# A change to a kernel

A Trainium2 kernel in raw Bass. Each change is traced through the code before it is run; then its result is given, and at the end why.

## The inputs

From the reference program:

~~~python
kernel_name = 'mk_dlrm_tower_d1_rec_r8_170c80'
~~~

The reference program's inputs, by name, type and shape:

~~~text
r_dense_t: float32 [512, 256]
ids: int32 [512, 26]
tbl_0: float32 [1250, 64]
tbl_1: float32 [12500, 64]
tbl_2: float32 [125000, 64]
tbl_3: float32 [12500, 64]
tbl_4: float32 [1250, 64]
tbl_5: float32 [1000, 64]
tbl_6: float32 [12500, 64]
tbl_7: float32 [1250, 64]
tbl_8: float32 [12500, 64]
tbl_9: float32 [125000, 64]
tbl_10: float32 [1000, 64]
tbl_11: float32 [1000, 64]
tbl_12: float32 [1250, 64]
tbl_13: float32 [12500, 64]
tbl_14: float32 [12500, 64]
tbl_15: float32 [12500, 64]
tbl_16: float32 [12500, 64]
tbl_17: float32 [1000, 64]
tbl_18: float32 [1000, 64]
tbl_19: float32 [1250, 64]
tbl_20: float32 [1000, 64]
tbl_21: float32 [125000, 64]
tbl_22: float32 [1000, 64]
tbl_23: float32 [1250, 64]
tbl_24: float32 [1000, 64]
tbl_25: float32 [1000, 64]
W_top1: float32 [768, 512]
b_top1: float32 [512]
W_top2: float32 [512, 256]
b_top2: float32 [256]
W_top3: float32 [256, 1]
L0_rec_Wd: float32 [128, 256]
L0_rec_gd: float32 [128]
L0_rec_bd: float32 [128]
L0_rec_Ws: float32 [128, 64]
L0_rec_gs: float32 [128]
L0_rec_bs: float32 [128]
L0_rec_Wsi: float32 [32, 26]
L0_rec_gsi: float32 [32]
L0_rec_bsi: float32 [32]
L0_rec_Wl: float32 [512, 528]
L0_rec_gl: float32 [512]
L0_rec_bl: float32 [512]
~~~

## The kernel

This version passes the check below. Lines that stand in the diff are not repeated here, as marked.

~~~python
from contextlib import ExitStack
import concourse.bass as bass
from concourse import mybir
F32 = mybir.dt.float32
I32 = mybir.dt.int32
ALU = mybir.AluOpType
ACT = mybir.ActivationFunctionType
AX = mybir.AxisListType.X
P = 128
BATCH, NSP, DSP = 512, 26, 64
E, PROJ = 128, 32
FLIN, FOUT = 512, 384
DENSE, H1, H2 = 256, 512, 256
EPS = 1e-5
GS = 4
ROWS = GS * NSP
UG = 4
US = UG * GS
UNITS = BATCH // US
BU = 8
BS = BU * US
BLOCKS = BATCH // BS
PAIRS = BATCH * NSP // P // 2
SLOTS = PAIRS // BLOCKS
# ... lines 25 to 30 stand in the diff
def pairs_until(m):
    return -(-(m * 2 * ROWS) // P)
def tower(nc, table, ids, small, rows, bs_rows, dense, wl, w1, w2, out):
    with ExitStack() as ctx:
        def sb(name, shape, dt=F32):
            return ctx.enter_context(nc.sbuf_tensor(name, shape, dt))
        def ps(name):
            return ctx.enter_context(nc.psum_tensor(name, [P, 512], F32))
        def sem(name):
            return ctx.enter_context(nc.semaphore(name))
        ids_sb = sb("ids_sb", [P, 2, 2 * PAIRS], I32)
        row_id = sb("row_id", [P, 2 * PAIRS], I32)
        small_sb = sb("small_sb", [P, SMALL[-1]])
        (wd_f, ws_sb, wsm_sb, wsi_sb, wsim_sb, gones_sb, eye_sb, cols_sb) = (
            small_sb[:, lo:hi] for lo, hi in zip(SMALL[:-1], SMALL[1:]))
        wd_sb = wd_f.rearrange("p (k e) -> p k e", k=KD)
        b1_c = cols_sb[:, 0:K1]
        b2_c = cols_sb[:, K1:K1 + K2]
        w3_c = cols_sb[:, K1 + K2:K1 + 2 * K2]
        gl_c = cols_sb[:, K1 + 2 * K2:K1 + 2 * K2 + KZ]
        bl_c = cols_sb[:, K1 + 2 * K2 + KZ:K1 + 2 * K2 + 2 * KZ]
        rows_sb = sb("rows_sb", [P, 3 * E + 2 * PROJ])
        gs_b, gd_b, bd_b = (rows_sb[:, n * E:(n + 1) * E] for n in range(3))
        gsi_b = rows_sb[:, 3 * E:3 * E + PROJ]
        bsi_b = rows_sb[:, 3 * E + PROJ:3 * E + 2 * PROJ]
        ones = sb("ones", [P, P])
        eps_c = sb("eps_c", [P, 1])
        means = sb("means", [P, 4])
        ws_c = sb("ws_c", [P, 2 * E])
        wsi_0 = sb("wsi_0", [ROWS, GS * PROJ])
# ... lines 61 to 67 stand in the diff
        xmv = sb("xmv", [P, 4, 2])
        xsd = sb("xsd", [P, 4])
        xr = sb("xr", [P, 4])
        xn = sb("xn", [P, 4, E])
        xg = sb("xg", [P, 4, E])
        xb = sb("xb", [P, 4, E])
        xT = sb("xT", [P, BATCH])
        g_sb = sb("g_sb", [P, SLOTS, P])
        sT = sb("sT", [P, SLOTS * P])
        square = sb("square", [P, 2, UG, E])
        ssA = sb("ssA", [P, 2, UG])
        sdA = sb("sdA", [P, 2, UG])
        rA = sb("rA", [P, 2, UG])
        y1 = sb("y1", [ROWS + 1, 2, UG, E])
        sqB = sb("sqB", [P, 2, US * PROJ])
# ... lines 83 to 90 stand in the diff
        rO = sb("rO", [P, BS])
        zn = sb("zn", [P, KZ, BS])
        zT = sb("zT", [P, KZ, BATCH])
        hd = sb("hd", [P, K1, BATCH])
        h1s = sb("h1s", [P, K1, BATCH])
        h1T = sb("h1T", [P, K1, BATCH])
        h2T = sb("h2T", [P, K2, BATCH])
        y_sb = sb("y_sb", [1, BATCH])
        psT, psZ = ps("psT"), ps("psZ")
        psS = psT[:, 2 * P:2 * P + BS]
# ... lines 101 to 137 stand in the diff
        def _(pool):
            pool.wait_ge(d_ids, 16)
            pool.tensor_tensor(row_id[:, :], ids_sb[:, 0, :], ids_sb[:, 1, :], ALU.add).then_inc(ids_added, 1)
            pool.wait_ge(ids_added, 1)
            for k in range(PAIRS):
                if k >= SLOTS:
                    pool.wait_ge(pair_transposed, k - SLOTS + 1)
                for h in range(2):
                    pool.indirect_dma_start(
                        g_sb[:, k % SLOTS, h * DSP:(h + 1) * DSP], None, table,
                        bass.IndirectOffsetOnAxis(row_id[:, 2 * k + h:2 * k + h + 1], 0),
                    ).then_inc(gathered[k % SLOTS], 16)
        @block.tensor
        def _(pe):
# ... lines 152 to 159 stand in the diff
            def project(u, m):
                pe.wait_ge(sT_ready, u + 1)
                if u >= 2:
                    pe.wait_ge(y1_ready, u - 1)
                for g in range(2):
                    mm = pe.matmul(psA[m % 2][0:ROWS, g * 2 * E:(g + 1) * 2 * E],
                                   sT[:, (2 * m + g) * ROWS:(2 * m + g + 1) * ROWS], ws_c[:, :],
                                   start=True, stop=True)
                mm.then_inc(A_done, 1)
            def mix(u, m):
                pe.wait_ge(y1_ready, u + 1)
                if u == 0:
                    pe.wait_ge(prep, WSI_C)
                    pe.wait_ge(d_bs, 16)
                if u >= 2:
                    pe.wait_ge(T_normed, u - 1)
                for g in range(UG):
                    mm = pe.matmul(psB[m % 2][:, g * P:(g + 1) * P], y1[:, m % 2, g, :], wsi_c[:, :],
# ... lines 178 to 197 stand in the diff
                    f, j = n // JQ, n % JQ
                    mm = pe.matmul(psW[b % 2][:, f * BS + s0:f * BS + s1], wl_sb[:, j, f * P:(f + 1) * P],
                                   Zt[:, b, j, s0:s1], start=(j == 0), stop=(j == JQ - 1))
                if hi == FC * JQ and s1 == BS:
                    mm.then_inc(W_done, 1)
            def linear_sums(b):
                pe.wait_ge(W_squared, b + 1)
                for f in range(FC):
# ... lines 206 to 284 stand in the diff
                    for f in range(K2):
                        mm = pe.matmul(psL[f][:, b0 * BS:b1 * BS], w2_sb[:, k, f * P:(f + 1) * P],
# ... lines 287 to 302 stand in the diff
                lo, hi = pairs_until(m), pairs_until(m + 1)
                act.wait_ge(pair_transposed, SLOTS * (u // BU) + hi)
                if u >= BU:
                    act.wait_ge(A_done, u - BU + 2)
                act.activation(sT[:, lo * P:hi * P], psT[:, 0:(hi - lo) * P], ACT.Copy).then_inc(sT_ready, 1)
            def squares_a(u, m):
                act.wait_ge(A_done, u + 1)
                for g in range(UG):
                    last = act.activation(square[0:ROWS, m % 2, g, :], psA[m % 2][0:ROWS, g * E:(g + 1) * E], ACT.Square,
                                          accum_out=ssA[0:ROWS, m % 2, g:g + 1])
                last.then_inc(A_summed, 1)
            def deviation_a(u, m):
                act.wait_ge(A_summed, u + 1)
                if u >= 2:
                    act.wait_ge(A_recip, u - 1)
                act.activation(sdA[0:ROWS, m % 2, :], ssA[0:ROWS, m % 2, :], ACT.Sqrt, bias=eps_c[0:ROWS, :],
                               scale=1.0 / E).then_inc(A_sd, 1)
            def squares_b(u, m):
                act.wait_ge(B_done, u + 1)
                if u >= 2:
                    act.wait_ge(B_summed, u - 1)
                act.activation(sqB[:, m % 2, :], psB[m % 2][:, :], ACT.Square).then_inc(B_squared, 1)
            def deviation_b(u, m):
                act.wait_ge(B_summed, u + 1)
                if u >= 2:
# ... lines 328 to 353 stand in the diff
                    act.wait_ge(W_summed, b)
                act.activation(sqO[:, :], psW[b % 2][:, :], ACT.Square).then_inc(W_squared, 1)
            def deviation_w(b):
                act.wait_ge(W_summed, b + 1)
                if b >= 1:
                    act.wait_ge(W_recip, b)
                act.activation(sdO[:, :], psS, ACT.Sqrt, bias=eps_c[:, :],
                               scale=1.0 / FLIN).then_inc(W_sd, 1)
            def scale_z(b):
                act.wait_ge(W_normed, b + 1)
                for k in range(KZ):
                    last = act.activation(zT[:, k, b * BS:(b + 1) * BS], zn[:, k, :], ACT.Identity,
# ... lines 366 to 432 stand in the diff
                dve.wait_ge(A_sd, u + 1)
                dve.reciprocal(rA[0:ROWS, m % 2, :], sdA[0:ROWS, m % 2, :]).then_inc(A_recip, 1)
            def norm_a(u, m):
                dve.wait_ge(A_recip, u + 1)
                if u >= 2:
                    dve.wait_ge(B_done, u - 1)
                for g in range(UG):
                    last = dve.scalar_tensor_tensor(
                        out=y1[0:ROWS, m % 2, g, :], in0=psA[m % 2][0:ROWS, g * E:(g + 1) * E],
                        scalar=rA[0:ROWS, m % 2, g:g + 1], in1=gs_b[0:ROWS, :], op0=ALU.mult, op1=ALU.mult)
                last.then_inc(y1_ready, 1)
            def sums_b(u, m):
                dve.wait_ge(B_squared, u + 1)
                dve.tensor_reduce(ssB[:, m % 2, :], sqB[:, m % 2, :].rearrange("p (s j) -> p s j", j=PROJ),
                                  AX, ALU.add).then_inc(B_summed, 1)
            def recip_b(u, m):
                dve.wait_ge(B_sd, u + 1)
                dve.reciprocal(rB[:, m % 2, :], sdB[:, m % 2, :]).then_inc(B_recip, 1)
            def norm_b(u, m):
# ... lines 452 to 468 stand in the diff
                dve.wait_ge(W_sd, b + 1)
                dve.reciprocal(rO[:, :], sdO[:, :]).then_inc(W_recip, 1)
            def norm_w(b):
                dve.wait_ge(W_recip, b + 1)
                if b >= 1:
                    dve.wait_ge(z_ready, b)
                dve.tensor_tensor(zn[:, :, :], psW[b % 2][:, 0:KZ * BS].rearrange("p (k s) -> p k s", k=KZ),
                                  rO[:, :].rearrange("p (o s) -> p o s", o=1).broadcast_to([P, KZ, BS]),
                                  ALU.mult).then_inc(W_normed, 1)
            dve.memset(eps_c[:, :], EPS).then_inc(prep, 1)
            dve.memset(ones[:, :], 1.0).then_inc(prep, 1)
            dve.wait_ge(d_small, 16)
            dve.tensor_reduce(means[0:ROWS, 0:1], wsi_sb[0:ROWS, :], AX, ALU.add).then_inc(prep, 1)
            dve.tensor_reduce(means[:, 1:2], ws_sb, AX, ALU.add).then_inc(prep, 1)
            dve.wait_ge(prep, 4)
            dve.tensor_scalar(means[0:ROWS, 2:3], means[0:ROWS, 0:1], -1.0 / PROJ, None, ALU.mult)
            dve.tensor_scalar(means[:, 3:4], means[:, 1:2], -1.0 / E, None, ALU.mult).then_inc(prep, 1)
            dve.wait_ge(prep, 5)
            dve.scalar_tensor_tensor(out=wsi_0[:, :], in0=wsim_sb[0:ROWS, :], scalar=means[0:ROWS, 2:3],
                                     in1=wsi_sb[0:ROWS, :], op0=ALU.mult, op1=ALU.add).then_inc(prep, 1)
            dve.scalar_tensor_tensor(out=ws_c[:, :], in0=wsm_sb, scalar=means[:, 3:4],
                                     in1=ws_sb, op0=ALU.mult, op1=ALU.add).then_inc(prep, 1)
            dve.wait_ge(wsi_summed, 1)
# ... lines 492 to 530 stand in the diff
                if 0 <= t < UNITS:
                    recip_a(t, t % BU)
                    norm_a(t, t % BU)
                if 0 <= t - 2 < UNITS:
                    scale_b(t - 2, (t - 2) % BU)
                if 0 <= t - 1 < UNITS:
                    sums_b(t - 1, (t - 1) % BU)
                if 0 <= t - 2 < UNITS:
# ... lines 539 to 565 stand in the diff
    from concourse.bass_utils import run_bass_kernel_spmd
    x = {k: np.asarray(v) for k, v in inputs.items()}
    tables = [x[f"tbl_{n}"] for n in range(NSP)]
    def chunks(a):
        return np.ascontiguousarray(a.reshape(-1, 2, ROWS).transpose(1, 0, 2).reshape(2, PAIRS, P)
                                    .transpose(2, 1, 0).reshape(P, 2 * PAIRS))
    def on_partitions(a):
        return np.ascontiguousarray(a.reshape(-1, P, a.shape[1]).transpose(1, 0, 2))
    def diagonal(a, n):
        d = np.zeros((n, a.shape[0], n, a.shape[1]), a.dtype)
        for i in range(n):
            d[i, :, i, :] = a
        return d.reshape(n * a.shape[0], n * a.shape[1])
    starts = np.cumsum([0] + [t.shape[0] for t in tables[:-1]]).astype(np.int32)
    gather_ones = np.eye(ROWS, ROWS + 1, dtype=np.float32)
    gather_ones[:, ROWS] = 1.0
    q, i, j = np.meshgrid(np.arange(4), np.arange(1, PROJ + 1), np.arange(JQ), indexing="ij")
    j = q * JQ + j
    pairs = PROJ * (PROJ + 1) // 2
    at = np.where(i > j, i * (i - 1) // 2 + j, pairs).reshape(P, JQ)
    wl = x["L0_rec_Wl"].T
    wl = np.concatenate([wl, np.zeros((1, FLIN), wl.dtype)])[at]
    w1 = x["W_top1"]
    cols = np.concatenate([x["b_top1"].reshape(K1, P), x["b_top2"].reshape(K2, P), x["W_top3"].reshape(K2, P),
                           x["L0_rec_gl"][:FOUT].reshape(KZ, P), x["L0_rec_bl"][:FOUT].reshape(KZ, P)]).T
    def full(a):
        return np.concatenate([a, np.zeros((P - a.shape[0], a.shape[1]), a.dtype)])
    arrays = {
        "table": np.concatenate(tables, axis=0),
        "ids": np.stack([chunks(x["ids"]), chunks(np.broadcast_to(starts, (BATCH, NSP)))], axis=1),
        "small": np.concatenate([full(a) for a in (
            on_partitions(x["L0_rec_Wd"].T).reshape(P, KD * E),
            diagonal(x["L0_rec_Ws"].T, 2), diagonal(np.ones((DSP, E), np.float32), 2),
            diagonal(x["L0_rec_Wsi"].T, GS), diagonal(np.ones((NSP, PROJ), np.float32), GS),
            gather_ones, np.eye(P, dtype=np.float32), cols)], axis=1),
        "rows": np.concatenate([x[f"L0_rec_{n}"] for n in ("gs", "gd", "bd", "gsi", "bsi")])[None, :],
        "bs_rows": np.ascontiguousarray(np.broadcast_to(x["L0_rec_bs"], (1, 2, UG, E))),
        "dense": on_partitions(x["r_dense_t"].T),
        "wl": wl,
        "w1": on_partitions(np.concatenate([w1[:FOUT], w1[FLIN:]])),
        "w2": on_partitions(x["W_top2"]),
    }
    nc = bacc.Bacc("TRN2", target_bir_lowering=False, num_devices=1)
    args = [nc.dram_tensor(f"in_{n}", a.shape, mybir.dt.from_np(a.dtype), kind="ExternalInput").ap()
            for n, a in arrays.items()]
    out = nc.dram_tensor("out_y", (BATCH, 1), F32, kind="ExternalOutput").ap()
    tower(nc, *args, out)
    r = run_bass_kernel_spmd(nc, [{f"in_{n}": a for n, a in arrays.items()}], core_ids=[0])
    return r.results[0]["out_y"]
~~~

## The check

Each version is built for the chip and then run in the instruction-level simulator with its race detector on. The run must end, and the outputs must be finite and agree with the reference within bounds. A version can fail by a data race, a semaphore race, a deadlock, NaN or inf, wrong values, a read of memory that it has not written, or a refusal by the build. The simulator fills memory that was never written with NaN and refuses most reads of bytes that still belong to an earlier tile.

## Change 1, to the kernel above

~~~diff
--- before.py
+++ after.py
@@ -25,6 +25,7 @@
 JQ = PROJ // 4
 KD, KZ, K1, K2 = DENSE // P, FOUT // P, H1 // P, H2 // P
 FC = FLIN // P
+WL_PIECES = 4
 SMALL = [0]
 for width in (KD * E, 2 * E, 2 * E, GS * PROJ, GS * PROJ, ROWS + 1, P, K1 + 2 * K2 + 2 * KZ):
     SMALL.append(SMALL[-1] + width)
@@ -61,7 +62,8 @@
         wsi_c = sb("wsi_c", [ROWS + 1, GS * PROJ])
         dense_sb = sb("dense_sb", [P, KD, BATCH])
         wl_sb = sb("wl_sb", [P, JQ, FLIN])
-        wl_mean = sb("wl_mean", [P, 2 * JQ])
+        wl_neg = sb("wl_neg", [P, FLIN])
+        wl_mean = sb("wl_mean", [P, JQ])
         w1_sb = sb("w1_sb", [P, KZ + KD, H1])
         w2_sb = sb("w2_sb", [P, K1, H2])
         xstat = sb("xstat", [P, 4, 6])
@@ -83,8 +85,7 @@
         ssB = sb("ssB", [P, 2, US])
         sdB = sb("sdB", [P, 2, US])
         rB = sb("rB", [P, 2, US])
-        T = sb("T", [P, 2, US, PROJ])
-        Tx = sb("Tx", [P, 2, US, PROJ])
+        T = sb("T", [P, 2, US, 1 + PROJ])
         Zt = sb("Zt", [P, BLOCKS, JQ, BS])
         sqO = sb("sqO", [P, FC * BS])
         sdO = sb("sdO", [P, BS])
@@ -101,37 +102,51 @@
         psW = [ps("psW0"), ps("psW1")]
         psA = [ps("psA0"), ps("psA1")]
         psB = [ps("psB0"), ps("psB1")]
+        psX = psW[0]
+        psD = [psW[1], psW[0], psW[1], psW[0]]
         psH = [psA[0], psA[1], psB[0], psB[1]]
-        d_ids, d_small, d_rows, d_bs, d_dense, d_wl, d_w1, d_w2, d_out = (
-            sem(n) for n in ("d_ids", "d_small", "d_rows", "d_bs", "d_dense", "d_wl", "d_w1", "d_w2", "d_out"))
+        psL = [psZ, psW[0]]
+        psY = psT
+        d_ids, d_small, d_rows, d_bs, d_dense, d_wl, d_w1d, d_w1, d_w2, d_out = (
+            sem(n) for n in ("d_ids", "d_small", "d_rows", "d_bs", "d_dense", "d_wl", "d_w1d", "d_w1", "d_w2", "d_out"))
         gathered = [sem(f"gathered{n}") for n in range(SLOTS)]
         ids_added = sem("ids_added")
         prep = sem("prep")
         wsi_summed = sem("wsi_summed")
         x_mul, x_sd, x_tr = sem("x_mul"), sem("x_sd"), sem("x_tr")
         xT_ready = sem("xT_ready")
-        wl_ready = sem("wl_ready")
+        wl_summed, wl_ready = sem("wl_summed"), sem("wl_ready")
         pair_transposed, sT_ready = sem("pair_transposed"), sem("sT_ready")
         A_done, A_summed, A_sd, A_recip, y1_ready = (sem(n) for n in ("A_done", "A_summed", "A_sd", "A_recip",
                                                                       "y1_ready"))
         B_done, B_squared, B_summed, B_sd, B_recip = (sem(n) for n in ("B_done", "B_squared", "B_summed", "B_sd",
                                                                        "B_recip"))
-        T_normed, T_scaled, T_ready, Tx_ready = (sem(n) for n in ("T_normed", "T_scaled", "T_ready", "Tx_ready"))
+        T_normed, T_scaled, T_ready, x_in = (sem(n) for n in ("T_normed", "T_scaled", "T_ready", "x_in"))
         Z_done, Z_kept = sem("Z_done"), sem("Z_kept")
         W_done, W_squared, W_summed, W_sd, W_recip, W_normed, z_ready = (
             sem(n) for n in ("W_done", "W_squared", "W_summed", "W_sd", "W_recip", "W_normed", "z_ready"))
         h1_done, h1_ready, h2_done, h2_ready, y_done, y_ready = (
             sem(n) for n in ("h1_done", "h1_ready", "h2_done", "h2_ready", "y_done", "y_ready"))
         hd_done, hd_ready, h1_sum = sem("hd_done"), sem("hd_ready"), sem("h1_sum")
-        WSI_0, WS_C, WSI_C, X_MV = 6, 7, 8, 10
+        WSI_0, WS_C, WSI_C, X_STAT, X_MV, X_R, X_N, X_G = range(6, 14)
         block = ctx.enter_context(nc.Block())
         @block.sync
         def _(sp):
             sp.dma_start(ids_sb[:, :, :], ids).then_inc(d_ids, 16)
             sp.dma_start(small_sb[:, :], small).then_inc(d_small, 16)
-            sp.dma_start(wl_sb[:, :, :], wl).then_inc(d_wl, 16)
+            sp.wait_ge(gathered[1], 32)
+            sp.dma_start(w1_sb[:, KZ:, :], w1[:, KZ:, :]).then_inc(d_w1d, 16)
+            for n in range(WL_PIECES):
+                sp.wait_ge(gathered[2 + n], 32)
+                if n:
+                    sp.wait_ge(d_wl, 16 * n)
+                js = slice(n * JQ // WL_PIECES, (n + 1) * JQ // WL_PIECES)
+                sp.dma_start(wl_sb[:, js, :], wl[:, js, :]).then_inc(d_wl, 16)
+            sp.wait_ge(gathered[2 + WL_PIECES], 32)
+            sp.dma_start(w1_sb[:, 0:KZ, :], w1[:, 0:KZ, :]).then_inc(d_w1, 16)
+            sp.wait_ge(gathered[SLOTS - 1], 32)
             sp.dma_start(w2_sb[:, :, :], w2).then_inc(d_w2, 16)
-            sp.wait_ge(y_ready, 1)
+            sp.wait_ge(y_ready, 2)
             sp.dma_start(out.rearrange("b o -> o b"), y_sb[:, :]).then_inc(d_out, 16)
             sp.wait_ge(d_out, 16)
         @block.gpsimd
@@ -152,8 +167,6 @@
             def transposes(u, m):
                 if u:
                     pe.wait_ge(sT_ready, u)
-                if u >= 2 * BU + 6 and m == 6:
-                    pe.wait_ge(W_sd, u // BU - 1)
                 for n, k in enumerate(range(pairs_until(m), pairs_until(m + 1))):
                     pe.wait_ge(gathered[k], 32 * (u // BU + 1))
                     pe.transpose(psT[:, n * P:(n + 1) * P], g_sb[:, k, :], eye_sb).then_inc(pair_transposed, 1)
@@ -178,20 +191,20 @@
                                    start=True, stop=True)
                 mm.then_inc(B_done, 1)
             def inner(u, m):
-                pe.wait_ge(Tx_ready, u + 1)
-                if u >= 1:
-                    pe.wait_ge(Z_kept, u)
-                for g in range(UG):
-                    mm = pe.matmul(psZ[:, g * P:(g + 1) * P],
-                                   T[:, m % 2, g * GS:(g + 1) * GS, :].rearrange("p c i -> p (c i)"),
-                                   Tx[:, m % 2, g * GS:(g + 1) * GS, :].rearrange("p c j -> p (c j)"),
-                                   start=True, stop=True)
+                pe.wait_ge(T_ready, u + 1)
+                pe.wait_ge(x_in, u + 1)
+                if u >= 2:
+                    pe.wait_ge(Z_kept, u - 1)
+                for s in range(US):
+                    mm = pe.matmul(psZ[(m % 2) * PROJ:(m % 2 + 1) * PROJ, s * PROJ:(s + 1) * PROJ],
+                                   T[:, m % 2, s, 1:1 + PROJ], T[:, m % 2, s, 0:PROJ], start=True, stop=True)
                 mm.then_inc(Z_done, 1)
             def linear(b, lo, hi, s0=0, s1=BS):
                 if lo == 0:
                     pe.wait_ge(Z_kept, BU * b + s1 // US)
                     if b == 0:
                         pe.wait_ge(wl_ready, 1)
+                        pe.wait_ge(hd_ready, K1)
                     elif b >= 2:
                         pe.wait_ge(W_normed, b - 1)
                 for n in range(lo, hi):
@@ -206,79 +219,25 @@
                     mm = pe.matmul(psS, ones[:, :], sqO[:, f * BS:(f + 1) * BS],
                                    start=(f == 0), stop=(f == FC - 1))
                 mm.then_inc(W_summed, 1)
+            def dense_part(f, k):
+                if f == 0 and k == 0:
+                    pe.wait_ge(d_w1d, 16)
+                if f == 1 and k == 0:
+                    pe.wait_ge(prep, X_N)
+                if f >= 2 and k == 0:
+                    pe.wait_ge(hd_ready, f - 1)
+                mm = pe.matmul(psD[f][:, :], w1_sb[:, KZ + k, f * P:(f + 1) * P], dense_sb[:, k, :],
+                               start=(k == 0), stop=(k == KD - 1))
+                if k == KD - 1:
+                    mm.then_inc(hd_done, 1)
+            def add_dense(f):
+                pe.matmul(psH[f][:, BATCH - BS:BATCH], eye_sb, hd[:, f, BATCH - BS:BATCH], start=True, stop=False)
             def layer1(f, b0, b1):
                 for k in range(KZ):
                     mm = pe.matmul(psH[f][:, b0 * BS:b1 * BS], w1_sb[:, k, f * P:(f + 1) * P],
-                                   zT[:, k, b0 * BS:b1 * BS], start=(k == 0), stop=(k == KZ - 1))
+                                   zT[:, k, b0 * BS:b1 * BS], start=(k == 0 and b1 < BLOCKS), stop=(k == KZ - 1))
                 if b1 >= BLOCKS - 1:
                     mm.then_inc(h1_done, 1)
-            pe.wait_ge(d_dense, 16)
-            pe.wait_ge(d_small, 16)
-            for s in range(4):
-                for k in range(KD):
-                    mm = pe.matmul(psB[0][:, s * E:(s + 1) * E], dense_sb[:, k, s * P:(s + 1) * P],
-                                   wd_sb[:, k, :], start=(k == 0), stop=(k == KD - 1))
-            mm.then_inc(x_mul, 1)
-            pe.wait_ge(prep, WSI_0)
-            pe.matmul(psZ[0:ROWS + 1, 0:GS * PROJ], gones_sb[0:ROWS, :], wsi_0[:, :], start=True,
-                      stop=True).then_inc(wsi_summed, 1)
-            pe.wait_ge(d_w1, 16)
-            for f in range(K1):
-                if f == 3:
-                    pe.wait_ge(hd_ready, 1)
-                for k in range(KD):
-                    mm = pe.matmul((psA[1], psW[0], psW[1], psA[1])[f][:, :], w1_sb[:, KZ + k, f * P:(f + 1) * P],
-                                   dense_sb[:, k, :], start=(k == 0), stop=(k == KD - 1))
-                mm.then_inc(hd_done, 1)
-                if f == 0:
-                    transposes(0, 0)
-                if f == 2:
-                    pe.wait_ge(prep, WS_C)
-                    project(0, 0)
-            def step(t):
-                b, n = (t - 11) // BU, (t - 11) % BU
-                if 0 <= t + 2 < UNITS:
-                    transposes(t + 2, (t + 2) % BU)
-                if b in (0, 1):
-                    linear(b, 4 * n, 4 * n + 4)
-                if b == 2 and n < 6:
-                    linear(b, 4 * n, 4 * n + 4 if n < 5 else FC * JQ)
-                if t == UNITS + 1:
-                    linear(BLOCKS - 1, 0, FC * JQ, 0, BS // 2)
-                if 0 <= t - 3 < UNITS:
-                    inner(t - 3, (t - 3) % BU)
-                if t == 1:
-                    pe.wait_ge(x_tr, 1)
-                    for s in range(4):
-                        mm = pe.transpose(psZ[:, s * P:(s + 1) * P], xb[:, s, :], eye_sb)
-                    mm.then_inc(x_tr, 1)
-                if 0 <= t < UNITS:
-                    mix(t, t % BU)
-                if 0 <= t + 2 < UNITS:
-                    if t == -1:
-                        pe.wait_ge(hd_ready, 4)
-                    project(t + 2, (t + 2) % BU)
-                if b in (1, 2) and n == 0:
-                    linear_sums(b - 1)
-            for t in range(-1, UNITS):
-                step(t)
-            step(UNITS)
-            pe.wait_ge(y1_ready, UNITS)
-            pe.wait_ge(z_ready, 2)
-            layer1(0, 0, 2)
-            layer1(1, 0, 2)
-            step(UNITS + 1)
-            linear_sums(2)
-            pe.wait_ge(T_normed, UNITS)
-            layer1(2, 0, 2)
-            layer1(3, 0, 2)
-            step(UNITS + 2)
-            pe.wait_ge(z_ready, 3)
-            for f in range(K1):
-                layer1(f, 2, 3)
-            linear(BLOCKS - 1, 0, FC * JQ, BS // 2, BS)
-            pe.wait_ge(d_w2, 16)
-            psL = (psZ, psW[0])
             def layer2(b0, b1):
                 for k in range(K1):
                     pe.wait_ge(h1_ready, k + 1 + (K1 if b1 == BLOCKS else 0))
@@ -287,16 +246,80 @@
                                        h1T[:, k, b0 * BS:b1 * BS], start=(k == 0), stop=(k == K1 - 1))
                         if k == K1 - 1:
                             mm.then_inc(h2_done, 1)
+            def output(b0, b1):
+                for k in range(K2):
+                    pe.wait_ge(h2_ready, (K2 if b1 == BLOCKS else 0) + k + 1)
+                    mm = pe.matmul(psY[0:1, b0 * BS:b1 * BS], w3_c[:, k:k + 1], h2T[:, k, b0 * BS:b1 * BS],
+                                   start=(k == 0), stop=(k == K2 - 1))
+                mm.then_inc(y_done, 1)
+            pe.wait_ge(d_dense, 16)
+            pe.wait_ge(d_small, 16)
+            for s in range(4):
+                for k in range(KD):
+                    mm = pe.matmul(psX[:, s * E:(s + 1) * E], dense_sb[:, k, s * P:(s + 1) * P],
+                                   wd_sb[:, k, :], start=(k == 0), stop=(k == KD - 1))
+            mm.then_inc(x_mul, 1)
+            transposes(0, 0)
+            pe.wait_ge(prep, WSI_0)
+            pe.matmul(psZ[0:ROWS + 1, 0:GS * PROJ], gones_sb[0:ROWS, :], wsi_0[:, :], start=True,
+                      stop=True).then_inc(wsi_summed, 1)
+            pe.wait_ge(prep, WS_C)
+            project(0, 0)
+            def step(t):
+                b, n = (t - 11) // BU, (t - 11) % BU
+                if 0 <= t + 2 < UNITS:
+                    transposes(t + 2, (t + 2) % BU)
+                if b in (0, 1):
+                    linear(b, 4 * n, 4 * n + 4)
+                if b == 2 and n < 5:
+                    ends = (0, 4, 8, 12, 20, FC * JQ)
+                    linear(b, ends[n], ends[n + 1])
+                if 0 <= t - 3 < UNITS:
+                    inner(t - 3, (t - 3) % BU)
+                if t == 2:
+                    pe.wait_ge(x_tr, 1)
+                    for s in range(4):
+                        mm = pe.transpose(psZ[:, s * P:(s + 1) * P], xb[:, s, :], eye_sb)
+                    mm.then_inc(x_tr, 1)
+                if 0 <= t < UNITS:
+                    mix(t, t % BU)
+                if 0 <= t + 2 < UNITS:
+                    project(t + 2, (t + 2) % BU)
+                if b in (1, 2) and n == 1:
+                    linear_sums(b - 1)
+                if 2 <= t < 2 + K1 * KD:
+                    dense_part((t - 2) // KD, (t - 2) % KD)
+            for t in range(-1, UNITS):
+                step(t)
+            step(UNITS)
+            linear(BLOCKS - 1, 0, FC * JQ, 0, BS // 2)
+            step(UNITS + 1)
+            linear_sums(2)
+            pe.wait_ge(y1_ready, UNITS)
+            pe.wait_ge(d_w1, 16)
+            pe.wait_ge(z_ready, 2)
+            layer1(0, 0, 2)
+            layer1(1, 0, 2)
+            step(UNITS + 2)
+            linear(BLOCKS - 1, 0, FC * JQ, BS // 2, BS - US)
+            pe.wait_ge(T_normed, UNITS)
+            layer1(2, 0, 2)
+            layer1(3, 0, 2)
+            linear(BLOCKS - 1, 0, FC * JQ, BS - US, BS)
+            pe.wait_ge(z_ready, 3)
+            for f in range(K1):
+                layer1(f, 2, 3)
             linear_sums(BLOCKS - 1)
+            for f in range(K1):
+                add_dense(f)
+            pe.wait_ge(d_w2, 16)
             layer2(0, BLOCKS - 1)
             pe.wait_ge(z_ready, BLOCKS)
             for f in range(K1):
                 layer1(f, BLOCKS - 1, BLOCKS)
+            output(0, BLOCKS - 1)
             layer2(BLOCKS - 1, BLOCKS)
-            for k in range(K2):
-                pe.wait_ge(h2_ready, K2 + k + 1)
-                mm = pe.matmul(psW[1][0:1, :], w3_c[:, k:k + 1], h2T[:, k, :], start=(k == 0), stop=(k == K2 - 1))
-            mm.then_inc(y_done, 1)
+            output(BLOCKS - 1, BLOCKS)
         @block.scalar
         def _(act):
             def rows_out(u, m):
@@ -328,26 +351,31 @@
                     act.wait_ge(B_recip, u - 1)
                 act.activation(sdB[:, m % 2, :], ssB[:, m % 2, :], ACT.Sqrt, bias=eps_c[:, :],
                                scale=1.0 / PROJ).then_inc(B_sd, 1)
-            def with_x(u, m):
+            def enter_x(u, m):
                 if u >= 2:
                     act.wait_ge(Z_done, u - 1)
-                else:
+                if u == 0:
                     act.wait_ge(xT_ready, 1)
-                act.activation(Tx[:, m % 2, :, 0:1], xT[:, u * US:(u + 1) * US].rearrange("p (s o) -> p s o", o=1),
-                               ACT.Copy)
-                act.wait_ge(T_ready, u + 1)
-                act.activation(Tx[:, m % 2, :, 1:PROJ], T[:, m % 2, :, 0:PROJ - 1], ACT.Copy).then_inc(Tx_ready, 1)
-            def keep_z(u, m, part):
+                act.activation(T[:, m % 2, :, 0:1], xT[:, u * US:(u + 1) * US].rearrange("p (s o) -> p s o", o=1),
+                               ACT.Copy).then_inc(x_in, 1)
+            def keep_z(u, m):
                 act.wait_ge(Z_done, u + 1)
-                b = u // BU
-                for c in part:
-                    src = psZ[c * PROJ:(c + 1) * PROJ, :].rearrange("p (g q j) -> p g q j", g=UG, j=JQ)
-                    for q in range(4):
-                        dst = Zt[q * PROJ:(q + 1) * PROJ, b, :, m * US:(m + 1) * US].rearrange(
-                            "p j (g c) -> p g c j", c=GS)
-                        last = act.activation(dst[:, :, c, :], src[:, :, 4 * c + q, :], ACT.Copy)
-                if GS - 1 in part:
-                    last.then_inc(Z_kept, 1)
+                src = psZ[(m % 2) * PROJ:(m % 2 + 1) * PROJ, :].rearrange("p (s q j) -> p s q j", s=US, j=JQ)
+                for q in range(4):
+                    dst = Zt[q * PROJ:(q + 1) * PROJ, u // BU, :, m * US:(m + 1) * US].rearrange("p j s -> p s j")
+                    last = act.activation(dst, src[:, :, q, :], ACT.Copy)
+                last.then_inc(Z_kept, 1)
+            def sum_wl(j):
+                act.wait_ge(d_wl, 16 * (j * WL_PIECES // JQ + 1))
+                if j:
+                    act.wait_ge(wl_summed, j)
+                act.activation(wl_neg[:, :], wl_sb[:, j, :], ACT.Copy, scale=-1.0 / FLIN,
+                               accum_out=wl_mean[:, j:j + 1]).then_inc(wl_summed, 1)
+            def center_wl(j):
+                act.wait_ge(wl_summed, j + 1)
+                last = act.activation(wl_sb[:, j, :], wl_sb[:, j, :], ACT.Identity, bias=wl_mean[:, j:j + 1])
+                if j == JQ - 1:
+                    last.then_inc(wl_ready, 1)
             def squares_w(b):
                 act.wait_ge(W_done, b + 1)
                 if b >= 1:
@@ -366,67 +394,66 @@
                                           bias=bl_c[:, k:k + 1], scale=gl_c[:, k:k + 1])
                 last.then_inc(z_ready, 1)
             act.dma_start(dense_sb[:, :, :], dense).then_inc(d_dense, 16)
-            act.dma_start(w1_sb[:, :, :], w1).then_inc(d_w1, 16)
             act.dma_start(rows_sb[:, :], rows.broadcast_to([P, rows.shape[1]])).then_inc(d_rows, 16)
             act.dma_start(y1[ROWS:ROWS + 1, :, :, :], bs_rows).then_inc(d_bs, 16)
+            rows_out(0, 0)
             act.wait_ge(prep, X_MV)
             act.activation(xsd[:, :], xmv[:, :, 1], ACT.Sqrt, bias=eps_c[:, :]).then_inc(x_sd, 1)
-            for f in range(K1):
-                if f == 1:
-                    rows_out(0, 0)
-                act.wait_ge(hd_done, f + 1)
-                act.activation(hd[:, f, :], (psA[1], psW[0], psW[1], psA[1])[f][:, :], ACT.Identity,
-                               bias=b1_c[:, f:f + 1]).then_inc(hd_ready, 1)
             def step(t):
                 b, n = (t - 11) // BU, (t - 11) % BU
-                if b in (1, 2) and n == 0:
-                    squares_w(b - 1)
-                if b in (1, 2) and n == 1:
-                    deviation_w(b - 1)
-                if t == UNITS + 1:
-                    squares_w(2)
-                if t == UNITS + 2:
-                    deviation_w(2)
-                if t == 2:
-                    act.wait_ge(x_tr, 2)
-                    act.activation(xT[:, :], psZ[:, :], ACT.Copy).then_inc(xT_ready, 1)
-                if 0 <= t - 3 < UNITS:
-                    with_x(t - 3, (t - 3) % BU)
                 if t + 2 < UNITS:
                     rows_out(t + 2, (t + 2) % BU)
                 if 0 <= t + 1 < UNITS:
                     squares_a(t + 1, (t + 1) % BU)
                     deviation_a(t + 1, (t + 1) % BU)
                 if 0 <= t - 3 < UNITS:
-                    keep_z(t - 3, (t - 3) % BU, (0, 1, 2))
+                    keep_z(t - 3, (t - 3) % BU)
                 if 0 <= t - 1 < UNITS:
                     deviation_b(t - 1, (t - 1) % BU)
-                if 0 <= t - 3 < UNITS:
-                    keep_z(t - 3, (t - 3) % BU, (3,))
                 if 0 <= t < UNITS:
                     squares_b(t, t % BU)
-                if (b in (1, 2) and n == 1):
+                if t == 2:
+                    act.wait_ge(x_tr, 2)
+                    act.activation(xT[:, :], psZ[:, :], ACT.Copy).then_inc(xT_ready, 1)
+                if 0 <= t - 2 < UNITS:
+                    enter_x(t - 2, (t - 2) % BU)
+                if 2 <= t < 2 + JQ:
+                    sum_wl(t - 2)
+                if 3 <= t < 3 + JQ:
+                    center_wl(t - 3)
+                if t > 2 and (t - 2) % KD == 0 and (t - 2) // KD <= K1:
+                    f = (t - 2) // KD - 1
+                    act.wait_ge(hd_done, f + 1)
+                    act.activation(hd[:, f, :], psD[f][:, :], ACT.Identity, bias=b1_c[:, f:f + 1]).then_inc(hd_ready, 1)
+                if b in (1, 2) and n == 0:
+                    squares_w(b - 1)
+                if b in (1, 2) and n == 1:
+                    deviation_w(b - 1)
+                if b in (1, 2) and n == 2:
                     scale_z(b - 1)
+                if t == UNITS:
+                    squares_w(2)
+                if t == UNITS + 1:
+                    deviation_w(2)
             for t in range(-1, UNITS + 3):
                 step(t)
             scale_z(2)
-            def relu1(f, s0, s1):
-                act.activation(h1T[:, f, s0:s1], h1s[:, f, s0:s1], ACT.Relu).then_inc(h1_ready, 1)
             for f in range(K1):
                 act.wait_ge(h1_sum, f + 1)
-                relu1(f, 0, BATCH - BS)
+                act.activation(h1T[:, f, 0:BATCH - BS], h1s[:, f, 0:BATCH - BS], ACT.Relu).then_inc(h1_ready, 1)
             squares_w(BLOCKS - 1)
             deviation_w(BLOCKS - 1)
-            scale_z(BLOCKS - 1)
-            psL = (psZ, psW[0])
-            for s0, s1 in ((0, BATCH - BS), (BATCH - BS, BATCH)):
-                for f in range(K1 if s0 else 0):
-                    act.wait_ge(h1_sum, K1 + f + 1)
-                    relu1(f, s0, s1)
+            def relu2(s0, s1):
                 for f in range(K2):
                     act.wait_ge(h2_done, (K2 if s0 else 0) + f + 1)
                     act.activation(h2T[:, f, s0:s1], psL[f][:, s0:s1], ACT.Relu,
                                    bias=b2_c[:, f:f + 1]).then_inc(h2_ready, 1)
+            scale_z(BLOCKS - 1)
+            relu2(0, BATCH - BS)
+            for f in range(K1):
+                act.wait_ge(h1_done, K1 + f + 1)
+                act.activation(h1T[:, f, BATCH - BS:BATCH], psH[f][:, BATCH - BS:BATCH], ACT.Relu).then_inc(h1_ready, 1)
+            relu2(BATCH - BS, BATCH)
         @block.vector
         def _(dve):
             def recip_a(u, m):
@@ -452,17 +479,17 @@
                 dve.wait_ge(B_recip, u + 1)
                 if u >= 2:
                     dve.wait_ge(Z_done, u - 1)
-                dve.tensor_tensor(T[:, m % 2, :, :], psB[m % 2][:, :].rearrange("p (s j) -> p s j", j=PROJ),
+                dve.tensor_tensor(T[:, m % 2, :, 1:], psB[m % 2][:, :].rearrange("p (s j) -> p s j", j=PROJ),
                                   rB[:, m % 2, :].rearrange("p (s o) -> p s o", o=1).broadcast_to([P, US, PROJ]),
                                   ALU.mult).then_inc(T_normed, 1)
             def scale_b(u, m):
                 dve.wait_ge(T_normed, u + 1)
-                dve.tensor_tensor(T[:, m % 2, :, :], T[:, m % 2, :, :],
+                dve.tensor_tensor(T[:, m % 2, :, 1:], T[:, m % 2, :, 1:],
                                   gsi_b.rearrange("p (o j) -> p o j", o=1).broadcast_to([P, US, PROJ]),
                                   ALU.mult).then_inc(T_scaled, 1)
             def shift_b(u, m):
                 dve.wait_ge(T_scaled, u + 1)
-                dve.tensor_tensor(T[:, m % 2, :, :], T[:, m % 2, :, :],
+                dve.tensor_tensor(T[:, m % 2, :, 1:], T[:, m % 2, :, 1:],
                                   bsi_b.rearrange("p (o j) -> p o j", o=1).broadcast_to([P, US, PROJ]),
                                   ALU.add).then_inc(T_ready, 1)
             def recip_w(b):
@@ -492,39 +519,30 @@
             dve.tensor_copy(wsi_c[:, :], psZ[0:ROWS + 1, 0:GS * PROJ]).then_inc(prep, 1)
             dve.wait_ge(x_mul, 1)
             for s in range(4):
-                last = dve.bn_stats(xstat[:, s, :], psB[0][:, s * E:(s + 1) * E])
+                last = dve.bn_stats(xstat[:, s, :], psX[:, s * E:(s + 1) * E])
             last.then_inc(prep, 1)
-            dve.wait_ge(prep, 9)
+            dve.wait_ge(prep, X_STAT)
             for s in range(4):
                 last = dve.bn_aggr(xmv[:, s, :], xstat[:, s, :])
             last.then_inc(prep, 1)
-            dve.wait_ge(x_sd, 1)
-            dve.reciprocal(xr[:, :], xsd[:, :]).then_inc(prep, 1)
-            dve.wait_ge(prep, 11)
-            for s in range(4):
-                last = dve.tensor_scalar(xn[:, s, :], psB[0][:, s * E:(s + 1) * E], xmv[:, s, 0:1], xr[:, s:s + 1],
-                                         ALU.subtract, ALU.mult)
-            last.then_inc(prep, 1)
-            dve.wait_ge(prep, 12)
             dve.wait_ge(d_rows, 16)
-            dve.tensor_tensor(xg[:, :, :], xn[:, :, :],
-                              gd_b.rearrange("p (o e) -> p o e", o=1).broadcast_to([P, 4, E]),
-                              ALU.mult).then_inc(prep, 1)
-            dve.wait_ge(prep, 13)
-            dve.tensor_tensor(xb[:, :, :], xg[:, :, :],
-                              bd_b.rearrange("p (o e) -> p o e", o=1).broadcast_to([P, 4, E]),
-                              ALU.add).then_inc(x_tr, 1)
-            dve.wait_ge(d_wl, 16)
-            dve.tensor_reduce(wl_mean[:, 0:JQ], wl_sb[:, :, :], AX, ALU.add).then_inc(prep, 1)
-            dve.wait_ge(prep, 14)
-            dve.tensor_scalar(wl_mean[:, JQ:2 * JQ], wl_mean[:, 0:JQ], 1.0 / FLIN, None,
-                              ALU.mult).then_inc(prep, 1)
-            dve.wait_ge(prep, 15)
-            def center_wl(j):
-                last = dve.tensor_scalar(wl_sb[:, j, :], wl_sb[:, j, :], wl_mean[:, JQ + j:JQ + j + 1], None,
-                                         ALU.subtract)
-                if j == JQ - 1:
-                    last.then_inc(wl_ready, 1)
+            def norm_x():
+                dve.wait_ge(x_sd, 1)
+                dve.reciprocal(xr[:, :], xsd[:, :]).then_inc(prep, 1)
+                dve.wait_ge(prep, X_R)
+                for s in range(4):
+                    last = dve.tensor_scalar(xn[:, s, :], psX[:, s * E:(s + 1) * E], xmv[:, s, 0:1], xr[:, s:s + 1],
+                                             ALU.subtract, ALU.mult)
+                last.then_inc(prep, 1)
+            def scale_x():
+                dve.wait_ge(prep, X_N)
+                dve.tensor_tensor(xg[:, :, :], xn[:, :, :],
+                                  gd_b.rearrange("p (o e) -> p o e", o=1).broadcast_to([P, 4, E]),
+                                  ALU.mult).then_inc(prep, 1)
+                dve.wait_ge(prep, X_G)
+                dve.tensor_tensor(xb[:, :, :], xg[:, :, :],
+                                  bd_b.rearrange("p (o e) -> p o e", o=1).broadcast_to([P, 4, E]),
+                                  ALU.add).then_inc(x_tr, 1)
             def step(t):
                 if 0 <= t - 2 < UNITS:
                     norm_b(t - 2, (t - 2) % BU)
@@ -539,27 +557,27 @@
                     shift_b(t - 2, (t - 2) % BU)
                 if 0 <= t - 1 < UNITS:
                     recip_b(t - 1, (t - 1) % BU)
-                if 0 <= t < JQ:
-                    center_wl(t)
+                if t == 0:
+                    norm_x()
+                if t == 1:
+                    scale_x()
                 b, n = (t - 11) // BU, (t - 11) % BU
-                if b in (1, 2) and n == 1:
+                if b in (1, 2) and n == 2:
                     recip_w(b - 1)
                     norm_w(b - 1)
             for t in range(0, UNITS + 2):
                 step(t)
             recip_w(2)
             norm_w(2)
-            def add_dense(f, s0, s1):
-                dve.wait_ge(h1_done, (K1 if s0 else 0) + f + 1)
-                dve.tensor_tensor(h1s[:, f, s0:s1], psH[f][:, s0:s1], hd[:, f, s0:s1], ALU.add).then_inc(h1_sum, 1)
             for f in range(K1):
-                add_dense(f, 0, BATCH - BS)
+                dve.wait_ge(h1_done, f + 1)
+                dve.tensor_tensor(h1s[:, f, 0:BATCH - BS], psH[f][:, 0:BATCH - BS], hd[:, f, 0:BATCH - BS],
+                                  ALU.add).then_inc(h1_sum, 1)
             recip_w(BLOCKS - 1)
             norm_w(BLOCKS - 1)
-            for f in range(K1):
-                add_dense(f, BATCH - BS, BATCH)
-            dve.wait_ge(y_done, 1)
-            dve.tensor_copy(y_sb[:, :], psW[1][0:1, :]).then_inc(y_ready, 1)
+            for n, (s0, s1) in enumerate(((0, BATCH - BS), (BATCH - BS, BATCH))):
+                dve.wait_ge(y_done, n + 1)
+                dve.tensor_copy(y_sb[:, s0:s1], psY[0:1, s0:s1]).then_inc(y_ready, 1)
 def kernel(**inputs):
     import numpy as np
     import concourse.bacc as bacc
~~~

### Trace

1. Hunks in order.
   - `WL_PIECES`; `wl_neg`, `wl_mean` [P,8]; `T` widened to 33 columns, `Tx` dropped.
   - Aliases `psX`, `psD`, `psL`, `psY = psT`; semaphores `d_w1d`, `wl_summed`, `x_in`; prep constants X_STAT, X_R, X_N and X_G added; sync loads w1 and wl in pieces.
   - PE: the `W_sd` wait leaves `transposes`; `inner` writes 32-partition halves of psZ; dense products move into the steps; `add_dense` moves to PE; `output` is split in two.
   - ACT: `enter_x`, `keep_z`, `sum_wl`, `center_wl`, new step order.
   - DVE: `norm_x`, `scale_x`, later `recip_w`, two output copies.

2. Sizes: JQ=8, UNITS=32, BU=8, BLOCKS=4, BS=128, SLOTS=13, K1=4, KD=2. `range(6, 14)` gives WSI_0=6, WS_C=7, WSI_C=8, X_STAT=9, X_MV=10, X_R=11, X_N=12, X_G=13. DVE increments: memsets 1-2, means 3-4, scaled means 5, wsi_0 6, ws_c 7, wsi_c 8, bn_stats 9, bn_aggr 10, xr 11, xn 12, xg 13. They agree.

3. Sync loads: could a `d_wl` wait be met by a different piece? `sp.wait_ge(d_wl, 16 * n)` precedes piece n, so only one is in flight. `sum_wl(j)` waits 16*(j*4//8+1): j=0,1 need 16 and j=6,7 need 64, matching slices 2n..2n+2. The `gathered[...] >= 32` waits concern first-round gathers, which need no transposed pair. Closed.

4. wl centering: `sum_wl` leaves minus the mean in `wl_mean[:, j]`, and `center_wl` waits `wl_summed >= j+1` before adding it as a bias. j=7 is summed at t=9 and centred at t=10; `linear(0, ...)` first runs at t=11 behind `wl_ready`. Correct.

5. The T layout: does `inner` read column 0 before it is written? `enter_x(u)` at t=u+2 increments `x_in`; `inner(u)` at t=u+3 waits `T_ready >= u+1` and `x_in >= u+1`. Reuse of T is held by `Z_done >= u-1` on both writers. lhsT columns 1:33 and rhs 0:32 reproduce the old T and Tx. Sixteen 32x32 outputs fill 512 psZ columns. Output starts are partitions 0 and 32, legal column tiles. The half is reused after `Z_kept >= u-1`. ACT may read partitions 0-31 while PE writes 32-63 of the same bank; the Trainium skill's PSUM page says different quadrants of one bank may be accessed together. That overlap is allowed.

6. psX and dense: x products sit in psW[0]. `dense_part(1,0)` at t=4 waits X_N=12, after the last psX read. f=2 waits `hd_ready >= 1`, f=3 waits 2. hd copies run at t=4,6,8,10, and `linear` of block 0 waits `hd_ready >= 4`. No clash.

7. psZ at the start: the wsi_c copy (prep 8) precedes `mix(0)`; the x transposes at t=2 come later. `xT` is read under `x_tr >= 2`; `enter_x(0)` follows it, so `inner(0)` is ordered behind. Closed.

8. Tail: `add_dense(f)` on PE writes psH[f][:,384:512] while DVE could read columns 0:384 of that bank? It follows `linear_sums(3)`, which waits `W_squared >= 4`; `squares_w(3)` on ACT follows the Relus that wait `h1_sum` up to 4, so all DVE reads have finished. The later layer-1 matmuls use start=False and accumulate on that seed. `layer2(3,4)` waits `h1_ready >= 5`, issued after the first `relu2` on ACT, whose queue is FIFO. Ordered.

9. The removed wait. `psS = psT[:, 2*P:2*P+BS]` is columns 256:384 of the psT bank. Transposes use n=0 or 1, columns 0:256, so bytes never overlap; the old wait `W_sd >= u//BU - 1` at u=22 and u=30 could only protect the bank. Formerly `linear_sums(0)` came at t=19 and the next transposes, u=22 (m=6), waited for `deviation_w(0)`. Now `linear_sums(b - 1)` runs at n==1: t=20, after `project(22)`. The next PE instructions are `transposes(23, 7)` at t=21. What holds them?
   - `pe.wait_ge(sT_ready, 23)` is met by `rows_out(22)`, the first call in ACT step 20, and `project(22)` already waited for that value.
   - `gathered[12] >= 96` depends on the gather of pair 38, released by pair_transposed 26, reached at the end of u=15.
   Neither follows `deviation_w(0)`, which sits at the end of ACT step 20, waits `W_summed >= 1` and reads psS across all 128 partitions.

10. Thus, once `linear_sums(0)` completes, PE may write psT[:,0:128] by `pe.transpose(psT[:, n * P:(n + 1) * P], ...)` while ACT reads psT[:,256:384]: same bank, same four quadrants, two engines, no edge. The Trainium skill's PSUM page states that a TensorE write and a ScalarE access to one bank and quadrant collide even at disjoint columns. Does any other PE wait reach ACT's `W_sd`? `W_recip` and `W_normed` follow it, but PE meets `W_normed` only in `linear(2, ...)` at t=27. The pattern returns at t=28/29 with `linear_sums(1)` and `transposes(31, 7)`.

11. `output`: the first half writes psT row 0, columns 0:384, over psS bytes, after `h2_ready`, which ACT raises after `deviation_w(3)`; ordered. But DVE's first copy of `psY[0:1, 0:384]` starts at `y_done >= 1`, and `output(3,4)` writes row 0, columns 384:512, waiting only for `h2_ready >= 3` and then 4 from ACT. No printed edge puts that DVE read first, so a second same-bank, same-partition pair is unordered, though work between makes overlap in time less likely.

12. Deadlock: ACT step 20's wait on `W_summed` needs PE step 20, whose `project(22)` needs `rows_out(22)`, earlier in ACT step 20. In the tail, `inner(31)` needs `Z_kept >= 30` from ACT t=32, and `linear` on 64:112 needs 31. No cycle appears.

13. Values, shapes and semaphores hold in these checks. The expected failure is a psT bank conflict, first between `transposes(23, 7)` and `deviation_w(0)`, with the output copy as the later one. Doubt remains over whether the detector orders accesses by bank or by bytes; the deleted wait guarded disjoint columns of this bank, which favours a reported conflict.

Verdict before the run: it fails with a data race (chance of passing: 22 in 100).

### Result

The version failed with a data race.

~~~text
PsumBankConflict: PSUM bank conflict (core 0): Activation READ(psT) and the earlier PE WRITE(psT) both use PSUM bank 0, partitions 0-31, and nothing orders them: the earlier instruction is PE instruction #522 and engine Activation is only synchronized with PE instructions through #521.
Prior Instruction I-1167 :  PE Matmult wait:S[gathered12]>=96 out=[dt.float32@psT_set:[[512, 128], [1, 128]]] in=[dt.float32@small_sb_set+1129:[[1271, 128], [1, 128]], dt.float32@g_sb_set+1536:[[1664, 128], [1, 128]]] start_tensor_calc=True stop_tensor_calc=True is_transpose=True tile_size=(128, 128) tile_position=(0, 0)  update:S[pair_transposed]++1
Current Instruction I-2364 : ACT Activation wait:S[W_summed]>=1 out=[dt.float32@sdO_set:[[128, 128], [1, 128]]] in=[dt.float32@psT_set+256:[[512, 128], [1, 128]], dt.float32@eps_c_set:[[1, 128], [1, 1]], 0.001953125, 0] func=ActivationFunctionType.Sqrt  update:S[W_sd]++1
~~~

## Trying a fix

Steps 9 and 10 found it: PE #522 is a transpose waiting on `gathered12`, while ACT's `deviation_w` is synchronized only through #521. PE must wait for `W_sd` before `transposes` at u=23 and 31. Step 11's output copy has the same slip and needs `y_ready`.

~~~diff
--- before.py
+++ after.py
@@ -168,4 +168,6 @@
                 if u:
                     pe.wait_ge(sT_ready, u)
+                if u >= 2 * BU + 7 and m == 7:
+                    pe.wait_ge(W_sd, u // BU - 1)
                 for n, k in enumerate(range(pairs_until(m), pairs_until(m + 1))):
                     pe.wait_ge(gathered[k], 32 * (u // BU + 1))
@@ -248,4 +250,6 @@
                             mm.then_inc(h2_done, 1)
             def output(b0, b1):
+                if b0:
+                    pe.wait_ge(y_ready, 1)
                 for k in range(K2):
                     pe.wait_ge(h2_ready, (K2 if b1 == BLOCKS else 0) + k + 1)
~~~

At u=23 and u=31 the waits ask for `W_sd` 1 and 2, raised by ACT steps 20 and 28, which need nothing from the next PE step, so no cycle arises. The second output half now follows DVE's first copy, which needs only `y_done` 1. The remaining risk is another same-bank pair late in the tail or in the left-out lines; the printed bank handovers all appear ordered, so a pass is likely. Chance of passing: 88 in 100.

The patched version passed the check.

The pass confirms that the two waits together leave no reported conflict and close no cycle in the simulator; the patched version was not run on a chip. It cures the fault with real order, keeps the later `linear_sums`, and gives up the overlap of `transposes(23, 7)` and `transposes(31, 7)` with `deviation_w`. The `y_ready` wait was not tested alone, so its need rests on the code.

## Why change 1 failed

The deciding rule is that two engines must not use one PSUM bank and quadrant with nothing ordering them, even at disjoint columns. It comes from the bank check and the Trainium skill's PSUM page. Before the change the sums came at t=19, and the wait in `transposes` held u=22 for `W_sd` 1. That page reports error 1004 and wrong reads, so overlap on a chip would do harm (not run).

The trace in hindsight. The verdict before the run was right, and by the real cause. Steps 9 and 10 decided it, and both findings hold. Recounted: u=23 gives 32*(2+1)=96, and pair 38 waits for pair_transposed 26, the end of u=15.

The "only" in step 10 is too strong: `linear(3, ...)` waits for `W_normed` too, and `project(23)` at t=21 waits for `sT_ready` 24, which ACT raises after `deviation_w(0)`. Both come after `transposes(23, 7)`, so the finding stands.

The doubt in step 13, bank or bytes, is settled: the message objects to one bank with disjoint columns. The second pair, from step 11, is supported by the code but was not reported by the failing run; the patched version orders it with `pe.wait_ge(y_ready, 1)`. The recurrence at t=28/29 follows from the same lines and was not reported either, since the failing run stopped at the first pair. In step 7 it is psZ that ACT reads under `x_tr >= 2`, and `xT` that it writes; the order claimed there holds. Every line marked as left out of the kernel stands in the diff of change 1, so neither the trace nor the fix rested on lines that are not shown.

To carry over. When a wait is deleted or a PSUM access is moved, list the accesses to that bank before and after it, and look for an edge between any two on different engines that share a quadrant of the bank, even when their columns are disjoint.
